# A change to a kernel

A Trainium2 kernel in Tile. Each change is traced through the code before it is run; then its result is given, and at the end why.

## The inputs

The reference program's inputs, by name, type and shape:

~~~text
x: float32 [4, 256, 256]
ctx_768: float32 [4, 4096, 192]
mask_BxS2_bf1: bool [4, 4096]
mask_BxS_bf1: bool [4, 256]
L0_xattn_Wq: float32 [256, 256]
L0_xattn_Wk: float32 [192, 256]
L0_xattn_Wv: float32 [192, 256]
L0_xattn_Wo: float32 [256, 256]
L0_attn_Wq: float32 [256, 512]
L0_attn_Wk: float32 [256, 512]
L0_attn_Wv: float32 [256, 512]
L0_attn_Wo: float32 [512, 256]
L0_ffn_gate_W: float32 [8, 256]
L0_ffn_gate_b: float32 [8]
L0_ffn_wi_W: float32 [1024, 256]
L0_ffn_wi_b: float32 [1024]
L0_ffn_wo_W: float32 [256, 1024]
L0_ffn_wo_b: float32 [256]
L0_ffn_lora_A: float32 [8, 4, 256]
L0_ffn_lora_B: float32 [8, 1024, 4]
L1_xattn_Wq: float32 [256, 128]
L1_xattn_Wk: float32 [192, 128]
L1_xattn_Wv: float32 [192, 256]
L1_xattn_W_film_in: float32 [256, 512]
L1_xattn_b_film_in: float32 [512]
L1_xattn_W_film_out: float32 [256, 512]
L1_xattn_b_film_out: float32 [512]
L1_xattn_g_norm_in: float32 [256]
L1_xattn_b_norm_in: float32 [256]
L1_xattn_g_norm_out: float32 [256]
L1_xattn_b_norm_out: float32 [256]
L1_xattn_g_ffn: float32 [256]
L1_xattn_b_ffn: float32 [256]
L1_xattn_W1: float32 [256, 1024]
L1_xattn_b1: float32 [1024]
L1_xattn_W2: float32 [1024, 256]
L1_xattn_b2: float32 [256]
L1_xattn_log_dt: float32 [256]
L1_xattn_A_re: float32 [256, 64]
L1_xattn_A_im: float32 [256, 64]
L1_xattn_C_re: float32 [256, 64]
L1_xattn_C_im: float32 [256, 64]
L1_xattn_D_skip: float32 [256]
L1_xattn_mod_gate: float32 []
L1_attn_Wq: float32 [256, 256]
L1_attn_bq: float32 [256]
L1_attn_Wk: float32 [256, 256]
L1_attn_bk: float32 [256]
L1_attn_Wv: float32 [256, 256]
L1_attn_bv: float32 [256]
L1_attn_Wp: float32 [256, 256]
L1_attn_bp: float32 [256]
L1_ffn_weight: float32 [256, 256]
L1_ffn_bias: float32 [256]
L1_ffn_delta_w: float32 [256, 8]
L1_ffn_delta_act: float32 [1]
~~~

## The kernel

This version passes the check below. Parts that the changes do not touch are left out, as marked.

~~~python
import math
from contextlib import ExitStack
from functools import partial
import numpy as np
import concourse.bass as bass
import concourse.tile as tile
from concourse import mybir
from concourse.masks import make_identity
F32 = mybir.dt.float32
BF16 = mybir.dt.bfloat16
I32 = mybir.dt.int32
U32 = mybir.dt.uint32
# ... lines 13 to 15 left out
AX = mybir.AxisListType
PSUM = bass.MemoryType.PSUM
P = 128
B, S, D = 4, 256, 256
NB = B * 2
G, DC = 4096, 192
GT = G // P
# ... lines 23 to 31 left out
def load(c, pool, name, shape, dt=F32):
# ... lines 33 to 40 left out
def load_k192(c, pool, name):
    n = c.a[name].shape[1]
    t = pool.tile([P, 2, n], F32, tag=name, name=name)
    c.nc.sync.dma_start(t[:, 0, :], c.a[name][0:P, :])
    c.nc.sync.dma_start(t[0:64, 1, :], c.a[name][P:DC, :])
    return t
# ... lines 47 to 78 left out
def to_channels(c, psum, out, src, n=NB, gain=None, bias=None):
    nc = c.nc
    for k in range(2):
        for i0 in range(0, n, 4):
            m = min(4, n - i0)
            ps = psum.tile([P, 512], F32, tag="mm", name="ps_t")
# ... lines 85 to 87 left out
            if gain is not None:
                nc.vector.tensor_scalar(dst, ps[:, : m * P], gain[:, k : k + 1], bias[:, k : k + 1], ALU.mult, ALU.add)
            elif (i0 // 4) % 2:
                nc.scalar.copy(dst, ps[:, : m * P])
            else:
                nc.vector.tensor_copy(dst, ps[:, : m * P])
def normed_channels(c, pool, psum):
    xnT = pool.tile([P, 2, B * S], F32, tag="xnT", name="xnT")
    with c.tc.tile_pool(name="norm", bufs=1) as tmp:
        xn = tmp.tile([P, NB, D], F32, tag="xn", name="xn")
        layernorm(c, tmp, xn, c.x)
        to_channels(c, psum, xnT, xn)
    return xnT
def attn_finish(c, pool, psum, o_ps, on):
    nc = c.nc
    o_sb = pool.tile([P, S], F32, tag="o_sb", name="o_sb")
    nc.scalar.copy(o_sb, o_ps)
    den = psum.tile([P, 512], F32, tag="mm", name="den")
    nc.tensor.matmul(den[:, :S], c.sel, o_sb, start=True, stop=True)
    rec = pool.tile([P, S], F32, tag="o_rec", name="o_rec")
    nc.vector.reciprocal(rec, den[:, :S])
    nc.vector.tensor_tensor(on, o_sb, rec, ALU.mult)
def add_projected(c, psum, b, ons, wo, bias=None):
    nc = c.nc
    n = len(ons)
    for tt in range(2):
        ps = psum.tile([P, 512], F32, tag="mm", name="ps_wo")
        for g in range(n):
            nc.tensor.matmul(
                ps[:, :D], ons[g][:, tt * P : (tt + 1) * P], wo[:, g, :], start=(g == 0), stop=(g == n - 1)
            )
        xi = c.x[:, 2 * b + tt, :]
        nc.vector.tensor_tensor(xi, ps[:, :D], xi, ALU.add)
        if bias is not None:
            nc.gpsimd.tensor_tensor(xi, xi, bias, ALU.add)
# ... lines 123 to 130 stand in the diff
    nc = c.nc
    mu = pool.tile([64, S], U8, tag="mu", name="mu")
    nc.sync.dma_start(mu, c.a["gmask"].rearrange("b (a k) -> (b a) k", k=S))
# ... lines 134 to 209 stand in the diff
                    w.wq[:, k, g * P : (g + 1) * P],
                    xnT[:, k, b * S : (b + 1) * S],
                    start=(k == 0),
                    stop=(k == 1),
# ... lines 214 to 320 stand in the diff
    for i in range(4):
        nc.tensor.transpose(ps[:, i * P : (i + 1) * P], cx[:, i, 0:P], c.ident)
    nc.vector.tensor_copy(out[:, 0, :], ps)
    ps = psum.tile([P, 512], F32, tag="mm", name="ps_c1")
    for i in range(4):
        nc.tensor.transpose(ps[0:64, i * P : (i + 1) * P], cx[:, i, P:DC], c.ident)
    nc.scalar.copy(out[0:64, 1, :], ps[0:64, :])
def with_maxima(c, psum, mexp, qz, qz2):
    nc = c.nc
    ps = psum.tile([P, 512], F32, tag="mm", name="ps_m")
    for tt in range(2):
        nc.tensor.transpose(ps[:, tt * P : (tt + 1) * P], mexp[:, tt, :], c.ident)
    for h in range(4):
        hs = slice(32 * h, 32 * h + 32)
        nc.vector.tensor_tensor(qz2[hs, h, :], ps[hs, :S], qz[hs, h, :], ALU.add)
def l0_attn_weights(c, pool):
    w = Ctx()
    w.wq = load_k(c, pool, "a0_wq")
    w.wk = load_k(c, pool, "a0_wk")
    w.wv = load_k(c, pool, "a0_wv")
    w.wo = load_k(c, pool, "a0_wo")
    w.decay = load(c, pool, "decay", [P, 2, S])
    return w
def l0_attn(c, w, beside):
    nc, tc = c.nc, c.tc
    with ExitStack() as es:
        one = es.enter_context(tc.tile_pool(name="a0_one", bufs=1))
        big = es.enter_context(tc.tile_pool(name="a0_big", bufs=3, space=PSUM))
        psum = es.enter_context(tc.tile_pool(name="a0_ps", bufs=3, space=PSUM))
        acc = es.enter_context(tc.tile_pool(name="a0_acc", bufs=2, space=PSUM))
        xnT = normed_channels(c, one, psum)
        two = es.enter_context(tc.tile_pool(name="a0_two", bufs=2))
        zs = []
        for i in range(2):
            z = one.tile([P, 3, 4, S], F32, tag=f"z{i}", name=f"z{i}")
            nc.gpsimd.memset(z, 0.0)
            zs.append(z)
# ... lines 358 to 361 left out
                ps = big.tile([P, 2, S], F32, tag="big", name="ps_s0")
# ... lines 363 to 365 left out
            ps = big.tile([P, 4, P], F32, tag="big", name="ps_s1")
# ... lines 367 to 370 left out
        for b in range(B):
# ... lines 372 to 375 left out
                    ps = psum.tile([P, 512], F32, tag="mm", name="ps_n")
# ... lines 377 to 386 left out
            for g in range(4):
# ... lines 388 to 391 left out
                for i, wt in enumerate((w.wq, w.wk)):
                    ps = psum.tile([P, 512], F32, tag="mm", name="ps_qk")
# ... lines 394 to 404 left out
                    for h in range(4):
                        hs = slice(32 * h, 32 * h + 32)
                        nc.gpsimd.tensor_copy(z[hs, i, h, :], t[hs, :])
                qt, kt = qk
                p0, p1 = masked_scores(kt, z[:, 0, :, :], 0, "p")
                u0, u1 = masked_scores(qt, z[:, 1, :, :], 1, "u")
                ps = acc.tile([P, 512], F32, tag="acc", name="ps_w")
                for h in range(4):
                    hs, hc = slice(32 * h, 32 * h + 32), slice(g * P + 32 * h, g * P + 32 * h + 32)
                    nc.tensor.matmul(ps[hs, 0:S], kn[:, 0, hc], p0[:, h, :], start=True, stop=False)
                    nc.tensor.matmul(ps[hs, P:S], kn[:, 1, hc], p1[:, h, :], start=False, stop=True)
                for h in range(4):
                    hs = slice(32 * h, 32 * h + 32)
                    nc.scalar.copy(z[hs, 2, h, :], ps[hs, 0:S])
                ps = psum.tile([P, 512], F32, tag="mm", name="ps_u")
# ... lines 420 to 428 left out
                ps = acc.tile([P, 512], F32, tag="acc", name="ps_o")
                for h in range(4):
                    hs, hc = slice(32 * h, 32 * h + 32), slice(g * P + 32 * h, g * P + 32 * h + 32)
# ... lines 432 to 439 left out
        for _ in beside:
# ... lines 441 to 445 left out
    w.wo = load_k(c, pool, "f0_wo")
# ... lines 447 to 452 left out
def l0_ffn(c, w):
    nc, tc = c.nc, c.tc
    with ExitStack() as es:
        one = es.enter_context(tc.tile_pool(name="f0_one", bufs=1))
        psum = es.enter_context(tc.tile_pool(name="f0_ps", bufs=6, space=PSUM))
        xnT = normed_channels(c, one, psum)
        two = es.enter_context(tc.tile_pool(name="f0_two", bufs=2))
        ps = psum.tile([P, NB, 40], F32, tag="mm", name="ps_g")
# ... lines 461 to 491 left out
        for half in range(2):
            ps = psum.tile([P, 512], F32, tag="mm", name="ps_kt")
# ... lines 494 to 496 left out
        for half in range(2):
            ts = slice(half * 512, (half + 1) * 512)
# ... lines 499 to 501 left out
                ps = psum.tile([P, 512], F32, tag="mm", name="ps_h")
# ... lines 503 to 507 left out
                ps = psum.tile([P, 512], F32, tag="mm", name="ps_o")
# ... lines 509 to 544 left out
def s4d_kernel(c, pool):
# ... lines 546 to 548 left out
    def new(name, shape=n2):
        return pool.tile(shape, F32, tag="s4_" + name, name="s4_" + name)
# ... lines 551 to 563 left out
    k, h, u, sn, cs = new("k"), new("h"), new("u"), new("sn"), new("cs")
# ... lines 565 to 604 left out
    for lev in range(8):
# ... lines 606 to 609 left out
        halves = [slice(0, 64), slice(64, 128)]
        cmul(
# ... lines 612 to 614 left out
            [p.unsqueeze(2).to_broadcast([P, 2, m, 64]) for p in zs[0]],
# ... lines 616 to 620 left out
        yield
    for j in range(2):
        for a in range(16):
            v.tensor_tensor(prod, low[:, j, :, :], high[:, j, a, :].unsqueeze(1).to_broadcast([P, 16, P]), ALU.mult)
            v.tensor_reduce(out[:, j, 16 * a : 16 * a + 16], prod, AX.X, ALU.add)
            yield
    v.tensor_tensor(out[:, :, 0], out[:, :, 0], skip, ALU.add)
    nc.sync.dma_start(c.kern, out)
# ... lines 629 to 635 stand in the diff
    nc, tc = c.nc, c.tc
    units = [(b, tt, h) for b in range(B) for tt in range(2) for h in range(4)]
    bad = c.keep.tile([1, 1], I32, tag="bad", name="bad")
    with ExitStack() as es:
        one = es.enter_context(tc.tile_pool(name="x1_one", bufs=1))
        big = es.enter_context(tc.tile_pool(name="x1_big", bufs=2, space=PSUM))
        psum = es.enter_context(tc.tile_pool(name="x1_ps", bufs=1, space=PSUM))
        pst = es.enter_context(tc.tile_pool(name="x1_pt", bufs=2, space=PSUM))
        acc = es.enter_context(tc.tile_pool(name="x1_acc", bufs=1, space=PSUM))
        keep = one.tile([P, NB], F32, tag="keep", name="keep")
        nc.vector.tensor_copy(keep, w.keep)
        xT = one.tile([P, 2, B * S], F32, tag="xT", name="xT")
        with tc.tile_pool(name="x1_xt", bufs=1) as tmp:
            xt = tmp.tile([P, NB, D], F32, tag="xt", name="xt")
            layernorm(c, tmp, xt, c.x)
            nc.sync.dma_start(c.xt, xt)
            to_channels(c, psum, xT, xt)
        two = es.enter_context(tc.tile_pool(name="x1_two", bufs=2))
        four = es.enter_context(tc.tile_pool(name="x1_four", bufs=4))
# ... lines 655 to 686 stand in the diff
                    nc.tensor.matmul(
                        ps[:, :S],
                        w.wq[:, k, h * P : (h + 1) * P],
                        xT[:, k, b * S : (b + 1) * S],
                        start=(k == 0),
                        stop=(k == 1),
                    )
                nc.vector.tensor_scalar(q[:, h, :], ps[:, :S], 32.0 ** -0.5, c.cols[:, 6:7], ALU.mult, ALU.add)
            return q
        qs, cxs = {}, {}
        def load_ctx(b):
            cxs[b] = []
            for c4 in range(4):
                t = four.tile([P, 8, DC], F32, tag="cx", name="cx")
                nc.sync.dma_start(
                    t, c.a["ctx"][b, c4 * 1024 : (c4 + 1) * 1024, :].rearrange("(n p) c -> p n c", p=P)
                )
                cxs[b].append(t)
        def scores(u):
            b, tt, h = units[u]
            sc = []
# ... lines 708 to 714 stand in the diff
                        kt[hs, h, c4 * 512 : (c4 + 1) * 512],
                        start=True,
                        stop=True,
                    )
                t = scs.tile([P, 2, 512], F32, tag="sc", name="sc")
                nc.scalar.copy(t, ps)
                sc.append(t)
            return sc
        def chosen(u, sc):
            b, tt, h = units[u]
            cand = two.tile([P, 32, 8], F32, tag="cand", name="cand")
            for n in range(32):
                c4, i = divmod(n, 8)
                nc.vector.max(cand[:, n, :], sc[c4][:, i // 4, (i % 4) * P : (i % 4 + 1) * P])
# ... lines 729 to 738 left out
            for c4 in range(4):
                t = ews.tile([P, 2, 512], F32, tag="e", name="e")
                nc.scalar.activation(t, sc[c4], AF.Exp, bias=neg[:, 0:1])
                nc.vector.scalar_tensor_tensor(t, sc[c4], top[:, 31:32], t, ALU.is_ge, ALU.mult)
                e.append(t)
            e32 = two.tile([P, 32], F32, tag="e32", name="e32")
            nc.scalar.activation(e32, top, AF.Exp, bias=neg[:, 0:1])
            for c4 in range(4):
                nc.scalar.activation(
                    sc[c4], sc[c4], AF.Sign, bias=neg[:, 1:2], accum_out=counts[:, u, c4 : c4 + 1]
                )
            r = two.tile([P, 1], F32, tag="r", name="r")
            nc.vector.tensor_reduce(r, e32, AX.X, ALU.add)
# ... lines 752 to 756 left out
        def gathered(b, tt, es):
            ps_c = acc.tile([P, 512], F32, tag="acc", name="ps_c")
            n = 0
            for c4 in range(4):
                for half in range(2):
                    ps = pst.tile([P, 512], F32, tag="pt", name="ps_w")
                    for i in range(4):
                        for h, (e, diag) in enumerate(es):
                            nc.tensor.matmul(
                                ps[:, i * P : (i + 1) * P],
                                e[c4][:, half, i * P : (i + 1) * P],
# ... lines 768 to 772 left out
                    nc.scalar.copy(wT, ps)
                    for i in range(4):
                        t, j = divmod(half * 16 + c4 * 4 + i, 8)
                        nc.tensor.matmul(
                            ps_c[:, :DC], wT[:, i * P : (i + 1) * P], cxs[b][t][:, j, :], start=(n == 0), stop=(n == 31)
                        )
                        n += 1
                yield
            o = two.tile([P, DC], F32, tag="o", name="o")
            nc.scalar.copy(o, ps_c[:, :DC])
            nc.sync.dma_start(c.cn[:, 2 * b + tt, :], o)
        for _ in keys(0):
            pass
        qs[0] = queries(0)
        load_ctx(0)
        sc = {0: scores(0), 1: scores(1)}
        group, late, more = [], iter(()), iter(())
# ... lines 790 to 801 stand in the diff
            if h == 3:
                for _ in late:
                    pass
                if tt == 0 and b > 0:
                    load_ctx(b)
                late = gathered(b, tt, group)
                group = []
        for _ in late:
            pass
        sums = one.tile([P, len(units)], F32, tag="sums", name="sums")
        nc.vector.tensor_reduce(sums, counts, AX.X, ALU.add)
        most = one.tile([P, 1], F32, tag="most", name="most")
        nc.vector.tensor_reduce(most, sums, AX.X, ALU.max)
        ps = psum.tile([P, 512], F32, tag="mm", name="ps_b")
        nc.tensor.transpose(ps[0:1, 0:P], most, c.ident)
        worst = one.tile([1, 1], F32, tag="worst", name="worst")
        nc.vector.tensor_reduce(worst, ps[0:1, 0:P], AX.X, ALU.max)
        nc.vector.tensor_scalar(worst, worst, 63.5 - G, None, ALU.is_gt)
# ... lines 820 to 823 left out
def l1_context_general(c):
    nc, tc = c.nc, c.tc
    w = Ctx()
    with ExitStack() as es:
        one = es.enter_context(tc.tile_pool(name="x1_one", bufs=1))
        big = es.enter_context(tc.tile_pool(name="x1_big", bufs=2, space=PSUM))
        psum = es.enter_context(tc.tile_pool(name="x1_ps", bufs=2, space=PSUM))
        acc = es.enter_context(tc.tile_pool(name="x1_acc", bufs=2, space=PSUM))
        w.wq = load_k(c, one, "x1_wq")
        w.wk = load_k192(c, one, "x1_wk")
        w.keep = load(c, one, "x1_keep", [P, NB], dt=U8)
        out = one.tile([P, NB, DC], F32, tag="cn", name="cn")
        xT = one.tile([P, 2, B * S], F32, tag="xT", name="xT")
        with tc.tile_pool(name="xg_xt", bufs=1) as tmp:
# ... lines 838 to 840 left out
        two = es.enter_context(tc.tile_pool(name="x1_two", bufs=2))
# ... lines 842 to 852 left out
            cx = two.tile([P, GT, DC], F32, tag="cx", name="cx")
# ... lines 854 to 859 left out
        def keys_queries(b, cx):
            kts = [one.tile([P, G], F32, tag=f"kt{g}", name=f"kt{g}") for g in range(2)]
            for ch in range(8):
                cs = slice(ch * 512, (ch + 1) * 512)
# ... lines 864 to 867 left out
                ctxT = two.tile([P, 2, 512], F32, tag="ctxT", name="ctxT")
                ctx_channels(c, psum, ctxT, cx[:, ch * 4 : (ch + 1) * 4, :])
                for g in range(2):
                    gs = slice(g * P, (g + 1) * P)
                    ps = psum.tile([P, 512], F32, tag="mm", name="ps_k")
# ... lines 873 to 875 left out
            for g in range(2):
                ps = psum.tile([P, 512], F32, tag="mm", name="ps_q")
# ... lines 878 to 885 left out
                for j in range(2):
                    hs = slice(64 * j, 64 * j + 32)
# ... lines 888 to 890 left out
        cxs, kts = {0: load_ctx(0)}, {}
        def scores(u):
# ... lines 893 to 897 left out
            sc = two.tile([P, G], F32, tag="sc", name="sc")
            for c2 in range(4):
                ps = big.tile([P, 2, 512], F32, tag="big", name="ps_s")
                for j in range(2):
                    ch = 2 * c2 + j
# ... lines 903 to 911 left out
        def chosen(u, sc):
            b, tt, h = units[u]
            top = two.tile([P, 32], F32, tag="top", name="top")
            wk = two.tile([P, G], F32, tag="wk", name="wk")
# ... lines 916 to 935 left out
            ps_c = acc.tile([P, 512], F32, tag="acc", name="ps_c")
            for n0 in range(0, GT, 4):
                ps = psum.tile([P, 512], F32, tag="mm", name="ps_w")
# ... lines 939 to 955 left out
        sc = scores(0)
        late = None
        for u in range(len(units)):
            nxt = scores(u + 1) if u + 1 < len(units) else None
            got = chosen(u, sc)
            if late:
                late()
            late = partial(gathered, u, *got)
# ... lines 964 to 968 left out
    w.wv = load_k192(c, pool, "x1_wv")
# ... lines 970 to 982 left out
def l1_ssm(c, w):
    nc, tc = c.nc, c.tc
    with ExitStack() as es:
        one = es.enter_context(tc.tile_pool(name="s1_one", bufs=1))
        two = es.enter_context(tc.tile_pool(name="s1_two", bufs=2))
        psum = es.enter_context(tc.tile_pool(name="s1_ps", bufs=8, space=PSUM))
# ... lines 989 to 998 left out
        for k in range(2):
            ks = slice(k * P, (k + 1) * P)
            for half in range(2):
                ts = slice(half * 512, (half + 1) * 512)
                ps = psum.tile([P, 512], F32, tag="mm", name="ps_v")
# ... lines 1004 to 1010 left out
            ps = psum.tile([P, 512], F32, tag="mm", name="ps_f")
# ... lines 1012 to 1029 left out
            ps = psum.tile([P, 512], F32, tag="mm", name="ps_kt")
# ... lines 1031 to 1035 left out
            ps = psum.tile([P, 2, D], F32, tag="mm", name="ps_kh")
# ... lines 1037 to 1043 left out
        for f in range(2):
            for b in range(0, B, 2):
                pss = []
                for s in range(2):
                    ps = psum.tile([P, 2, D], F32, tag="mm", name="ps_xh")
# ... lines 1049 to 1054 left out
                kc, ks = (kh[:, f, s, :].unsqueeze(1).to_broadcast([P, 2, D]) for s in range(2))
# ... lines 1056 to 1063 left out
                ps = psum.tile([P, 2, D], F32, tag="mm", name="ps_y")
# ... lines 1065 to 1081 left out
        to_channels(c, psum, hT, xi, gain=w.gf, bias=w.bf)
        for half in range(2):
            ts = slice(half * 512, (half + 1) * 512)
            gT = two.tile([P, 8, 512], F32, tag="gT", name="gT")
            for j in range(8):
                ps = psum.tile([P, 512], F32, tag="mm", name="ps_h")
# ... lines 1088 to 1094 left out
                ps = psum.tile([P, 512], F32, tag="mm", name="ps_o")
# ... lines 1096 to 1111 left out
    w.wv = load_k(c, pool, "a1_wv")
# ... lines 1113 to 1118 left out
def l1_attn(c, w):
    nc, tc = c.nc, c.tc
    with ExitStack() as es:
        one = es.enter_context(tc.tile_pool(name="a1_one", bufs=1))
        big = es.enter_context(tc.tile_pool(name="a1_big", bufs=3, space=PSUM))
        psum = es.enter_context(tc.tile_pool(name="a1_ps", bufs=3, space=PSUM))
        acc = es.enter_context(tc.tile_pool(name="a1_acc", bufs=2, space=PSUM))
        xnT = normed_channels(c, one, psum)
        two = es.enter_context(tc.tile_pool(name="a1_two", bufs=2))
        nc.vector.tensor_scalar(w.qkb[:, 2, :], w.qkb[:, 2, :], c.cols[:, 5:6], None, ALU.add)
        qzs, mexps, vs = [], [], []
# ... lines 1130 to 1139 left out
        def values(b):
            for tt in range(2):
                ps = psum.tile([P, 512], F32, tag="mm", name="ps_v")
                for k in range(2):
                    nc.tensor.matmul(
                        ps[:, :D],
                        xnT[:, k, b * S + tt * P : b * S + (tt + 1) * P],
                        w.wv[:, k, :],
                        start=(k == 0),
                        stop=(k == 1),
                    )
                nc.vector.tensor_tensor(
                    vs[b % 2][:, tt, :, 0:16],
                    ps[:, :D].rearrange("p (h d) -> p h d", d=16),
                    w.bv.rearrange("p (h d) -> p h d", d=16),
                    ALU.add,
                )
# ... lines 1157 to 1160 left out
                ps = psum.tile([P, 512], F32, tag="mm", name="ps_qk")
# ... lines 1162 to 1173 left out
        def scored(u):
# ... lines 1175 to 1178 left out
            kt = two.tile([P, S], F32, tag="kt", name="kt")
            nc.gpsimd.tensor_tensor(kt, *rotated(b, g, 1), ALU.add)
            t0, t1 = rotated(b, g, 0)
            for h in range(4):
                hs = slice(32 * h, 32 * h + 32)
# ... lines 1184 to 1188 left out
                    ps = big.tile([P, heads, n], F32, tag="big", name="ps_n")
# ... lines 1190 to 1199 left out
        def weighted(u, kt):
            b, g = divmod(u, 4)
            qz = qzs[u % 2][:, 1, :, :]
            cm = w.causal[:, 2, :].unsqueeze(1)
            e0 = two.tile([P, 4, S], F32, tag="e0", name="e0")
            for hp in range(0, 4, 2):
                ps = big.tile([P, 2, S], F32, tag="big", name="ps_s0")
                nc.tensor.matmul(ps, kt[:, 0:P], qz[:, hp : hp + 2, :], start=True, stop=False)
                nc.tensor.matmul(ps[:, :, 0:P], c.ident, cm.to_broadcast([P, 2, P]), start=False, stop=True)
                nc.scalar.activation(e0[:, hp : hp + 2, :], ps, AF.Exp, scale=0.25)
            e1 = two.tile([P, 4, P], F32, tag="e1", name="e1")
            ps = big.tile([P, 4, P], F32, tag="big", name="ps_s1")
            nc.tensor.matmul(ps, kt[:, P:S], qz[:, :, P:S], start=True, stop=False)
            nc.tensor.matmul(ps, c.ident, cm.to_broadcast([P, 4, P]), start=False, stop=True)
            nc.scalar.activation(e1, ps, AF.Exp, scale=0.25)
            o_ps = acc.tile([P, 512], F32, tag="acc", name="o_ps")
            v = vs[b % 2]
            for h in range(4):
                hs = slice(32 * h, 32 * h + 32)
                nc.tensor.matmul(o_ps[hs, 0:S], v[:, 0, 4 * g + h, :], e0[:, h, :], start=True, stop=False)
                nc.tensor.matmul(o_ps[hs, P:S], v[:, 1, 4 * g + h, :], e1[:, h, :], start=False, stop=True)
            on = two.tile([P, S], F32, tag=f"on{g}", name=f"on{g}")
            attn_finish(c, two, psum, o_ps[:, :S], on)
            return on
        kt = scored(0)
        ons = []
        for u in range(16):
            nxt = scored(u + 1) if u + 1 < 16 else None
            ons.append(weighted(u, kt))
            kt = nxt
            if u % 4 == 3:
                add_projected(c, psum, u // 4, ons, w.wp, w.bp)
                ons = []
# ... lines 1233 to 1252 left out
def mxfp4(c, pool, x, n, factor):
    v = c.nc.vector
    shape = [P, n, 32]
# ... lines 1256 to 1258 left out
    v.tensor_reduce(scale, x, AX.X, ALU.max, apply_absolute_value=True)
# ... lines 1260 to 1271 left out
def l1_ffn(c, w, out):
    nc, tc = c.nc, c.tc
    with ExitStack() as es:
        one = es.enter_context(tc.tile_pool(name="f1_one", bufs=1))
        psum = es.enter_context(tc.tile_pool(name="f1_ps", bufs=4, space=PSUM))
# ... lines 1277 to 1279 left out
        to_channels(c, psum, wT, w.w, n=2)
        xn = one.tile([P, NB, D], F32, tag="xn", name="xn")
        layernorm(c, one, xn, c.x)
        xnT = one.tile([P, 2, B * S], F32, tag="xnT", name="xnT")
        for i0 in range(0, NB, 4):
            xs = xn[:, i0 : i0 + 4, :]
            mxfp4(
                c, one, xs.rearrange("p j (n k) -> p (j n) k", k=32), 32, factor[:, 16:17].to_broadcast([P, 32])
            )
            to_channels(c, psum, xnT[:, :, i0 * P : (i0 + 4) * P], xs, n=4)
        for i in range(NB):
            x = c.x[:, i, :]
            nc.gpsimd.tensor_tensor(x, x, w.b, ALU.add)
            ps = psum.tile([P, 512], F32, tag="mm", name="ps_o")
            for k in range(2):
                nc.tensor.matmul(
                    ps[:, :D], xnT[:, k, i * P : (i + 1) * P], wT[:, k, :], start=(k == 0), stop=(k == 1)
# ... lines 1297 to 1299 left out
def program(tc, a, out):
# ... lines 1301 to 1303 left out
    with ExitStack() as es:
# ... lines 1305 to 1313 left out
        dram = es.enter_context(tc.tile_pool(name="dram", bufs=1, space=bass.MemoryType.DRAM))
        c.mrow = dram.tile([B, G], F32, tag="mrow", name="mrow")
        c.kern = dram.tile([P, 2, S], F32, tag="kern", name="kern")
        c.xt = dram.tile([P, NB, D], F32, tag="xt", name="xt")
        c.cn = dram.tile([P, NB, DC], F32, tag="cn", name="cn")
# ... lines 1319 to 1326 stand in the diff
                l0_attn(c, w_a0, s4d_kernel(c, pool))
        with tc.tile_pool(name="x1_keep", bufs=1) as keep:
            c.keep = keep
            with tc.tile_pool(name="w_x1", bufs=1) as pool:
                w = l1_context_weights(c, pool)
# ... lines 1332 to 1335 left out
            with tc.tile_pool(name="w_s1", bufs=1) as pool:
# ... lines 1337 to 1341 left out
def _pad_cols(w, heads, width, to):
    k = w.shape[0]
    o = np.zeros((k, heads, to), np.float32)
    o[:, :, :width] = w.reshape(k, heads, width)
    return o.reshape(k, heads * to)
def _arrays(i):
    f = np.float32
    r = np.arange(P) % 32
    cols = np.zeros((P, 8), f)
    cols[:, 0] = r == 16
    cols[:, 1] = -(r == 17).astype(f)
    cols[:, 2] = np.where(r == 16, 1.0, np.where(r == 17, BIG, 0.0))
    cols[:, 3] = r == 17
    cols[:, 4] = np.where(np.arange(P) % 64 == 32, BIG, 0.0)
    cols[:, 5] = r == 16
    cols[:, 6] = np.arange(P) % 64 == 32
    sel = np.zeros((P, P), f)
    for m in range(P):
        sel[m // 32 * 32 + 16, m] = 1.0
    e = np.arange(S)[None, :] - np.arange(P)[:, None]
    decay = np.where(e >= 0, GAMMA ** np.maximum(e, 0).astype(np.float64), 0.0)
    ang = np.arange(S)[:, None] * (2 * np.arange(S)[None, :] + 1) * np.pi / (2 * S)
    swap = np.arange(D) ^ 1
    qk = [(i[f"L1_attn_W{n}"], i[f"L1_attn_b{n}"]) for n in "qk"]
    qk = [(wt[:, p], bs[p]) for wt, bs in qk for p in (slice(None), swap)]
    turn = np.arange(S)[None, :] / 10000.0 ** (np.arange(16) // 2 * 2.0 / 16)[:, None]
    rope = np.zeros((4, 32, 2, S))
    rope[:, :16, 0] = np.cos(turn)
    rope[:, :16, 1] = np.sin(turn) * np.where(np.arange(16) % 2, 1.0, -1.0)[:, None]
    rope[:, 16, 0] = 1.0
# ... lines 1372 to 1383 stand in the diff
        "x0_wq": _pad_cols(i["L0_xattn_Wq"], 16, 16, 32),
        "x0_wk": i["L0_xattn_Wk"],
        "x0_wv": i["L0_xattn_Wv"],
        "x0_wo": _pad_cols(i["L0_xattn_Wo"].T, 16, 16, 32).T,
# ... lines 1388 to 1392 left out
        "x1_mod": i["L1_xattn_mod_gate"].reshape(1),
# ... lines 1394 to 1401 left out
        "x1_gf": i["L1_xattn_g_ffn"].reshape(2, P).T,
        "x1_bf": i["L1_xattn_b_ffn"].reshape(2, P).T,
        "x1_w1": i["L1_xattn_W1"],
        "x1_b1": i["L1_xattn_b1"].reshape(8, P).T,
        "x1_w2": i["L1_xattn_W2"],
        "x1_b2": i["L1_xattn_b2"],
        "dft": np.concatenate([np.cos(ang), np.sin(ang)], 1).astype(f),
        "idft": (np.concatenate([np.cos(ang.T), np.sin(ang.T)]) / S).astype(f),
# ... lines 1410 to 1413 left out
        "a1_qkb": np.stack([_pad_cols(bs[None], 16, 16, 32).reshape(4, P).T for _, bs in qk], 1),
# ... lines 1415 to 1418 left out
        "rope": rope.reshape(P, 2, S).astype(f),
# ... lines 1420 to 1459 left out
~~~

## The check

Each version is built for the chip and then run in the instruction-level simulator with its race detector on. The run must end, and the outputs must be finite and agree with the reference within bounds. A version can fail by a data race, a semaphore race, a deadlock, NaN or inf, wrong values, a read of memory that it has not written, or a refusal by the build. The simulator fills memory that was never written with NaN and refuses most reads of bytes that still belong to an earlier tile. Tile gives a tile its slot at its first write; tiles of one tag take their slots in the order in which the code first writes them, while other ready work may be reordered; a deadlock over slots is found when the kernel is built.

## Change 1, to the kernel above

~~~diff
--- before.py
+++ after.py
@@ -123,8 +123,8 @@
 def l0_xattn_weights(c, pool):
     w = Ctx()
     w.wq = load_k(c, pool, "x0_wq")
-    w.wk = load_k192(c, pool, "x0_wk")
-    w.wv = load_k192(c, pool, "x0_wv")
+    w.wk = load_kk(c, pool, "x0_wk")
+    w.wv = load_kk(c, pool, "x0_wv")
     w.wo = load_k(c, pool, "x0_wo")
     return w
 def mask_rows(c, pool):
@@ -134,76 +134,98 @@
     mf = pool.tile([64, S], F32, tag="mf", name="mf")
     nc.vector.tensor_scalar(mf, mu, 1.0, BIG, ALU.subtract, ALU.mult)
     nc.sync.dma_start(c.mrow.rearrange("b (a k) -> (b a) k", k=S), mf)
+def context_keys(c, pool, b, c4, queue=None):
+    t = pool.tile([P, 1536], F32, tag="ctxT", name="ctxT")
+    (queue or c.nc.sync).dma_start(t, c.a["ctxT"][b, c4])
+    return t
+def load_kk(c, pool, name):
+    n = c.a[name].shape[1]
+    t = pool.tile([P, 2, n], F32, tag=name, name=name)
+    c.nc.sync.dma_start(t[:, 0, :], c.a[name][0:P, :])
+    for i in range(2):
+        c.nc.sync.dma_start(t[64 * i : 64 * i + 64, 1, :], c.a[name][P:DC, :])
+    return t
 def l0_xattn(c, w):
     nc, tc = c.nc, c.tc
     W = 17
+    LEAD = 18
     with ExitStack() as es:
         one = es.enter_context(tc.tile_pool(name="x0_one", bufs=1))
-        big = es.enter_context(tc.tile_pool(name="x0_big", bufs=3, space=PSUM))
+        ring = es.enter_context(tc.tile_pool(name="x0_ring", bufs=7, space=PSUM))
         acc = es.enter_context(tc.tile_pool(name="x0_acc", bufs=1, space=PSUM))
-        psum = es.enter_context(tc.tile_pool(name="x0_ps", bufs=1, space=PSUM))
-        mask_rows(c, one)
-        xnT = normed_channels(c, one, psum)
         two = es.enter_context(tc.tile_pool(name="x0_two", bufs=2))
+        def bank(name):
+            return ring.tile([P, 512], F32, tag="mm", name=name)
         kts, vs, mexps = [], [], []
-        for i in range(4):
-            kt = one.tile([P, G], F32, tag=f"kt{i}", name=f"kt{i}")
-            nc.gpsimd.memset(kt, 0.0)
-            for h in range(4):
-                nc.sync.dma_start(kt[32 * h + 16 : 32 * h + 17, :], c.a["ones"].unsqueeze(0))
+        for i in range(2):
+            kt = one.tile([P, 2, G], F32, tag=f"kt{i}", name=f"kt{i}")
             kts.append(kt)
-        for i in range(2):
             v = one.tile([P, GT * 8 * W + 16], F32, tag=f"v{i}", name=f"v{i}")
-            nc.gpsimd.memset(v, 1.0)
             vs.append(v)
             m = one.tile([P, 2, P], F32, tag=f"mexp{i}", name=f"mexp{i}")
-            nc.gpsimd.memset(m, 0.0)
             mexps.append(m)
-        def context(b, c2):
-            cs = slice(c2 * 1024, (c2 + 1) * 1024)
-            t = two.tile([P, 2, 1024], F32, tag="ctxT", name="ctxT")
-            nc.sync.dma_start(t[:, 0, :], c.a["ctxT"][b, 0:P, cs])
-            nc.sync.dma_start(t[0:64, 1, :], c.a["ctxT"][b, P:DC, cs])
-            return t
+        for j in range(2):
+            nc.gpsimd.memset(kts[0][:, j, :], 1.0)
+        def mask(b, gp):
+            for i in range(2):
+                nc.sync.dma_start(kts[gp][17:P:32, i, :], c.mrow[b].partition_broadcast(4))
         def keys(b, gp):
             gs = slice(gp * P, (gp + 1) * P)
-            for i in range(2):
-                for h in range(4):
-                    r = 32 * h + 17
-                    nc.sync.dma_start(kts[2 * gp + i][r : r + 1, :], c.mrow[b : b + 1, :])
-            for c2 in range(4):
-                ctxT = context(b, c2)
-                ps = big.tile([P, 2, 512], F32, tag="big", name="ps_k")
-                for j in range(2):
-                    cs = slice(j * 512, (j + 1) * 512)
-                    nc.tensor.matmul(ps[:, j, :], w.wk[:, 0, gs], ctxT[:, 0, cs], start=True, stop=False)
-                    nc.tensor.matmul(ps[:, j, :], w.wk[0:64, 1, gs], ctxT[0:64, 1, cs], start=False, stop=True)
-                ks = two.tile([P, 1024], F32, tag="ks", name="ks")
-                nc.scalar.copy(ks, ps.rearrange("p j n -> p (j n)"))
+            for c4 in range(4):
+                ctxT = context_keys(c, two, b, c4)
+                pss = [bank("ps_k0"), bank("ps_k1")]
+                for j, ps in enumerate(pss):
+                    nc.tensor.matmul(ps, w.wk[:, 0, gs], ctxT[:, j * 512 : (j + 1) * 512], start=True, stop=False)
+                for j, ps in enumerate(pss):
+                    hs = slice(64 * j, 64 * j + 64)
+                    nc.tensor.matmul(ps, w.wk[hs, 1, gs], ctxT[hs, 1024:1536], start=False, stop=True)
+                ks = two.tile([P, 2, 512], F32, tag="ks", name="ks")
+                for j, ps in enumerate(pss):
+                    nc.scalar.copy(ks[:, j, :], ps)
                 for i in range(2):
-                    kt = kts[2 * gp + i]
-                    for h in range(4):
-                        r = 64 * i + 16 * h
-                        nc.sync.dma_start(
-                            kt[32 * h : 32 * h + 16, c2 * 1024 : (c2 + 1) * 1024], ks[r : r + 16, :]
-                        )
+                    nc.sync.dma_start(
+                        kts[gp].rearrange("(h r) i n -> h r i n", r=32)[:, 0:16, i, c4 * 1024 : (c4 + 1) * 1024],
+                        ks[64 * i : 64 * i + 64].rearrange("(h r) j n -> h r (j n)", r=16),
+                    )
                 yield
         def values(b, gp):
             v = vs[gp]
             gs = slice(gp * P, (gp + 1) * P)
-            for c2 in range(4):
-                ctxT = context(b, c2)
-                ps = big.tile([P, 8, P], F32, tag="big", name="ps_v")
-                for i in range(8):
+            for c4 in range(4):
+                ctxT = context_keys(c, two, b, c4)
+                pss = [bank("ps_v0"), bank("ps_v1")]
+                for i in range(4):
                     ks = slice(i * P, (i + 1) * P)
-                    nc.tensor.matmul(ps[:, i, :], ctxT[:, 0, ks], w.wv[:, 0, gs], start=True, stop=False)
-                    nc.tensor.matmul(ps[:, i, :], ctxT[0:64, 1, ks], w.wv[0:64, 1, gs], start=False, stop=True)
-                o = v[:, c2 * 64 * W : (c2 + 1) * 64 * W].rearrange("p (n d) -> p n d", d=W)
-                nc.scalar.copy(o[:, :, 0:16], ps.rearrange("p n (h d) -> p (n h) d", d=16))
+                    for j, ps in enumerate(pss):
+                        k0 = j * 512 + i * P
+                        nc.tensor.matmul(ps[:, ks], ctxT[:, k0 : k0 + P], w.wv[:, 0, gs], start=True, stop=False)
+                    for j, ps in enumerate(pss):
+                        hs = slice(64 * j, 64 * j + 64)
+                        nc.tensor.matmul(
+                            ps[:, ks],
+                            ctxT[hs, 1024 + i * P : 1024 + (i + 1) * P],
+                            w.wv[hs, 1, gs],
+                            start=False,
+                            stop=True,
+                        )
+                for j, ps in enumerate(pss):
+                    n0 = (8 * c4 + 4 * j) * 8
+                    o = v[:, n0 * W : (n0 + 32) * W].rearrange("p (n d) -> p n d", d=W)
+                    nc.scalar.copy(o[:, :, 0:16], ps.rearrange("p (n d) -> p n d", d=16))
                 yield
+        mask_rows(c, one)
+        mask(0, 0)
+        xnT = normed_channels(c, one, ring)
+        for v, m in zip(vs, mexps):
+            nc.vector.memset(v[:, 0 : GT * 8 * W].rearrange("p (n d) -> p n d", d=W)[:, :, 16], 1.0)
+            nc.vector.memset(v[:, GT * 8 * W :], 1.0)
+            nc.vector.memset(m, 0.0)
+        for j in range(2):
+            nc.vector.memset(kts[1][:, j, :], 1.0)
+        qas, qbs, mxs = {}, {}, {}
         def queries(u):
             b, g = divmod(u, 4)
-            ps = psum.tile([P, 512], F32, tag="mm", name="ps_q")
+            ps = bank("ps_q")
             for k in range(2):
                 nc.tensor.matmul(
                     ps[:, :S],
@@ -214,107 +236,123 @@
                 )
             q = two.tile([P, S], F32, tag="qa", name="qa")
             nc.vector.tensor_scalar(q, ps[:, :S], 0.25, c.cols[:, 3:4], ALU.mult, ALU.add)
-            return q
-        def maxima(u, out):
-            q, kt = queries(u), kts[u % 4]
-            mx = two.tile([P, 2, 4, 8], F32, tag="mx", name="mx")
-            for tt in range(2):
-                for ch in range(8):
-                    for hp in range(2):
-                        ps = big.tile([P, 2, 512], F32, tag="big", name="ps_a")
-                        for j in range(2):
-                            hs = slice(32 * (2 * hp + j), 32 * (2 * hp + j) + 32)
-                            nc.tensor.matmul(
-                                ps[:, j, :],
-                                q[hs, tt * P : (tt + 1) * P],
-                                kt[hs, ch * 512 : (ch + 1) * 512],
-                                start=True,
-                                stop=True,
-                            )
-                        nc.vector.tensor_reduce(mx[:, tt, 2 * hp : 2 * hp + 2, ch], ps, AX.X, ALU.max)
-                        yield
+            qas[u] = q
+            mxs[u] = two.tile([P, 2, 4, 8], F32, tag="mx", name="mx")
+        def with_largest(u):
             mexp = mexps[u % 2]
             nc.vector.tensor_reduce(
-                mexp.rearrange("p t (h r) -> p t h r", r=32)[:, :, :, 16], mx, AX.X, ALU.max, negate=True
+                mexp.rearrange("p t (h r) -> p t h r", r=32)[:, :, :, 16], mxs.pop(u), AX.X, ALU.max, negate=True
             )
-            ps = psum.tile([P, 512], F32, tag="mm", name="ps_m")
+            ps = bank("ps_m")
             for tt in range(2):
                 nc.tensor.transpose(ps[:, tt * P : (tt + 1) * P], mexp[:, tt, :], c.ident)
             qb = two.tile([P, S], F32, tag="qb", name="qb")
-            nc.vector.tensor_tensor(qb, ps[:, :S], q, ALU.add)
-            out.append(qb)
-        def weighted(u, qb, out):
+            nc.vector.tensor_tensor(qb, ps[:, :S], qas.pop(u), ALU.add)
+            qbs[u] = qb
+        o_pss, late = {}, []
+        def sums(k):
+            if not late:
+                return
+            u, n, ew = late.pop(0)
             b, g = divmod(u, 4)
-            kt, v = kts[g], vs[g // 2]
-            o_ps = acc.tile([P, 512], F32, tag="o", name="o_ps")
-            late = None
-            def sums(kp, es):
-                for k in range(2):
-                    for h in range(4):
-                        n = 2 * kp + k
-                        c0 = (n * 8 + 4 * (g % 2) + h) * W
-                        nc.tensor.matmul(
-                            o_ps[32 * h : 32 * h + 32, :S],
-                            v[:, c0 : c0 + 32],
-                            es[h // 2][:, h % 2, k, :],
-                            start=(n == 0),
-                            stop=(n == GT - 1),
-                        )
-            for kp in range(GT // 2):
-                es = []
-                for hp in range(2):
-                    ps = big.tile([P, 2, 2, S], F32, tag="big", name="ps_s")
-                    for k in range(2):
-                        for j in range(2):
-                            hs = slice(32 * (2 * hp + j), 32 * (2 * hp + j) + 32)
-                            nc.tensor.matmul(
-                                ps[:, j, k, :],
-                                kt[hs, (2 * kp + k) * P : (2 * kp + k + 1) * P],
-                                qb[hs, :],
-                                start=True,
-                                stop=True,
-                            )
-                    e = two.tile([P, 2, 2, S], F32, tag=f"e{hp}", name=f"e{hp}")
-                    nc.scalar.activation(e, ps, AF.Exp)
-                    es.append(e)
-                    if hp == 0:
-                        yield
-                if late:
-                    sums(*late)
-                late = (kp, es)
-                yield
-            sums(*late)
-            out.append(o_ps)
-        def spread(steps, every):
-            for s in steps:
-                for _ in s:
-                    yield
-                    for _ in range(every - 1):
-                        yield
-        def drain(steps):
-            while steps:
-                steps = [s for s in steps if next(s, steps) is not steps]
-        got, ons = [], []
-        drain([keys(0, 0)])
-        drain([values(0, 0)])
-        drain([maxima(0, got)])
-        for u in range(16):
-            qb = got.pop()
-            outs = []
-            steps = [weighted(u, qb, outs)]
-            nb, ngp = divmod(u // 2 + 1, 2)
-            if nb < B:
-                steps.append(spread([(keys, values)[u % 2](nb, ngp)], 8))
-            if u + 1 < 16:
-                steps.append(maxima(u + 1, got))
-            drain(steps)
+            if n == 0:
+                o_pss[u] = acc.tile([P, 512], F32, tag="o", name="o_ps")
+            for h in range(4):
+                c0 = (n * 8 + 4 * (g % 2) + h) * W
+                nc.tensor.matmul(
+                    o_pss[u][32 * h : 32 * h + 32, :S],
+                    vs[g // 2][:, c0 : c0 + 32],
+                    ew[h][:, n % 2, :],
+                    start=(n == 0),
+                    stop=(n == GT - 1),
+                )
+            if n == GT - 1:
+                finish(u)
+        ons = []
+        def finish(u):
             b, g = divmod(u, 4)
-            on = two.tile([P, S], F32, tag=f"on{g}", name=f"on{g}")
-            attn_finish(c, two, psum, outs[0][:, :S], on)
+            on = one.tile([P, S], F32, tag=f"on{g}", name=f"on{g}")
+            attn_finish(c, two, ring, o_pss.pop(u)[:, :S], on)
             ons.append(on)
             if g == 3:
-                add_projected(c, psum, b, ons, w.wo)
-                ons = []
+                add_projected(c, ring, b, ons, w.wo)
+                ons.clear()
+        def step(s, a):
+            ew = {}
+            for hp in range(2):
+                work = []
+                ts, ta = {}, {}
+                for j in range(2):
+                    if s:
+                        ts[2 * hp + j] = bank("ps_s")
+                    if a:
+                        ta[2 - 2 * hp + j] = bank("ps_a")
+                def weigh(k):
+                    u, kp = s
+                    for h, ps in ts.items():
+                        hs = slice(32 * h, 32 * h + 32)
+                        ks = slice((2 * kp + k) * P, (2 * kp + k + 1) * P)
+                        nc.tensor.matmul(
+                            ps[:, k * S : (k + 1) * S],
+                            kts[u % 4 // 2][hs, u % 2, ks],
+                            qbs[u][hs, :],
+                            start=True,
+                            stop=True,
+                        )
+                if s:
+                    weigh(0)
+                if a:
+                    u, tt, ch = a
+                    for h, ps in ta.items():
+                        hs = slice(32 * h, 32 * h + 32)
+                        nc.tensor.matmul(
+                            ps,
+                            qas[u][hs, tt * P : (tt + 1) * P],
+                            kts[u % 4 // 2][hs, u % 2, ch * 512 : (ch + 1) * 512],
+                            start=True,
+                            stop=True,
+                        )
+                if s:
+                    weigh(1)
+                    for h, ps in ts.items():
+                        e = two.tile([P, 2, S], F32, tag=f"e{h}", name=f"e{h}")
+                        nc.scalar.activation(e, ps.rearrange("p (k n) -> p k n", k=2), AF.Exp)
+                        ew[h] = e
+                if a:
+                    for h, ps in ta.items():
+                        nc.vector.tensor_reduce(mxs[u][:, tt, h, ch : ch + 1], ps, AX.X, ALU.max)
+                sums(hp)
+            if s:
+                late.extend((s[0], 2 * s[1] + k, ew) for k in range(2))
+        n = 16 * 16
+        projections = {}
+        for u in range(14):
+            nb, ngp = divmod(u // 2 + 1, 2)
+            projections[u] = (keys, values)[u % 2](nb, ngp), nb, ngp
+        first_keys, first_values = keys(0, 0), values(0, 0)
+        queries(0)
+        for t in range(-LEAD, n):
+            if t < 0:
+                i = t + LEAD
+                if i < 16 and i % 4 == 0:
+                    next(first_keys, None)
+                if i % 4 == 2 or i == 17:
+                    next(first_values, None)
+            u, kp = divmod(t, 16)
+            ua, ka = divmod(t + LEAD, 16)
+            if ua < 16 and ka == 0 and ua > 0:
+                queries(ua)
+            step((u, kp) if t >= 0 else None, (ua, ka % 2, ka // 2) if ua < 16 else None)
+            if ua < 16 and ka == 15:
+                with_largest(ua)
+            if u in projections:
+                steps, nb, ngp = projections[u]
+                if kp == 0 and u % 2 == 0:
+                    mask(nb, ngp)
+                if kp % 3 == 0:
+                    next(steps, None)
+        for _ in range(2):
+            sums(0)
 def ctx_channels(c, psum, out, cx):
     nc = c.nc
     ps = psum.tile([P, 512], F32, tag="mm", name="ps_c0")
@@ -629,7 +667,7 @@
 def l1_context_weights(c, pool):
     w = Ctx()
     w.wq = load_k(c, pool, "x1_wq2")
-    w.wk = load_k192(c, pool, "x1_wku")
+    w.wk = load_kk(c, pool, "x1_wku")
     w.keep = load(c, pool, "x1_keep", [P, NB], dt=U8)
     return w
 def l1_context(c, w):
@@ -655,32 +693,34 @@
         scs = es.enter_context(tc.tile_pool(name="x1_sc", bufs=8))
         ews = es.enter_context(tc.tile_pool(name="x1_e", bufs=16))
         kt = one.tile([P, 4, G // 2], F32, tag="kt", name="kt")
+        for h in range(4):
+            for r in (32, 96):
+                nc.gpsimd.memset(kt[r : r + 32, h, :], 0.0)
         counts = one.tile([P, len(units), 4], F32, tag="counts", name="counts")
         def keys(b):
             for half in range(2):
-                for h in range(4):
-                    r = 64 * half + 32
+                r = 64 * half + 32
+                mrow = c.mrow[b : b + 1, half * (G // 2) : (half + 1) * (G // 2)]
+                nc.sync.dma_start(kt[r : r + 1, :, :], mrow.unsqueeze(1).to_broadcast([1, 4, G // 2]))
+            for c4 in range(4):
+                ctxT = context_keys(c, two, b, c4)
+                pss = [pst.tile([P, 512], F32, tag="pt", name=f"ps_k{j}") for j in range(2)]
+                for j, ps in enumerate(pss):
+                    nc.tensor.matmul(ps, w.wk[:, 0, :], ctxT[:, j * 512 : (j + 1) * 512], start=True, stop=False)
+                for j, ps in enumerate(pss):
+                    hs = slice(64 * j, 64 * j + 64)
+                    nc.tensor.matmul(ps, w.wk[hs, 1, :], ctxT[hs, 1024:1536], start=False, stop=True)
+                half, k0 = divmod(c4 * 1024, G // 2)
+                for j, ps in enumerate(pss):
+                    ks = two.tile([P, 512], F32, tag="ks", name="ks")
+                    nc.scalar.copy(ks, ps)
                     nc.sync.dma_start(
-                        kt[r : r + 1, h, :], c.mrow[b : b + 1, half * (G // 2) : (half + 1) * (G // 2)]
-                    )
-            for ch in range(8):
-                cs = slice(ch * 512, (ch + 1) * 512)
-                ctxT = two.tile([P, 2, 512], F32, tag="ctxT", name="ctxT")
-                nc.sync.dma_start(ctxT[:, 0, :], c.a["ctxT"][b, 0:P, cs])
-                nc.sync.dma_start(ctxT[0:64, 1, :], c.a["ctxT"][b, P:DC, cs])
-                ps = psum.tile([P, 512], F32, tag="mm", name="ps_k")
-                nc.tensor.matmul(ps, w.wk[:, 0, :], ctxT[:, 0, :], start=True, stop=False)
-                nc.tensor.matmul(ps, w.wk[0:64, 1, :], ctxT[0:64, 1, :], start=False, stop=True)
-                ks = two.tile([P, 512], F32, tag="ks", name="ks")
-                nc.scalar.copy(ks, ps)
-                half, k0 = divmod(ch * 512, G // 2)
-                for h in range(4):
-                    nc.sync.dma_start(
-                        kt[64 * half : 64 * half + 32, h, k0 : k0 + 512], ks[32 * h : 32 * h + 32, :]
+                        kt.rearrange("(a r) h n -> a h r n", r=64)[half, :, 0:32, k0 + j * 512 : k0 + (j + 1) * 512],
+                        ks.rearrange("(h r) n -> h r n", r=32),
                     )
                 yield
         def queries(b):
-            q = two.tile([P, 4, S], F32, tag="q", name="q")
+            q = one.tile([P, 4, S], F32, tag="q", name="q")
             for h in range(4):
                 ps = psum.tile([P, 512], F32, tag="mm", name="ps_q")
                 for k in range(2):
@@ -708,7 +748,7 @@
             for c4 in range(4):
                 ps = big.tile([P, 2, 512], F32, tag="big", name="ps_s")
                 for half in range(2):
-                    hs = slice(64 * half, 64 * half + 33)
+                    hs = slice(64 * half, 64 * half + 64)
                     nc.tensor.matmul(
                         ps[:, half, :],
                         qs[b][hs, h, tt * P : (tt + 1) * P],
@@ -790,12 +830,13 @@
         for u, (b, tt, h) in enumerate(units):
             group.append(chosen(u, sc.pop(u)))
             if u + 2 < len(units):
-                for _ in more if (u + 2) % 8 == 0 else ():
-                    pass
+                if (u + 2) % 8 == 0:
+                    for _ in more:
+                        pass
+                    qs[(u + 2) // 8] = queries((u + 2) // 8)
                 sc[u + 2] = scores(u + 2)
             if u % 8 == 5 and b + 1 < B:
                 more = keys(b + 1)
-                qs[b + 1] = queries(b + 1)
             for _ in range(4):
                 next(more, None)
             next(late, None)
@@ -1319,8 +1360,8 @@
         with tc.tile_pool(name="w_a0", bufs=1) as pool_a0:
             with tc.tile_pool(name="w_x0", bufs=1, side="right") as pool:
                 w = l0_xattn_weights(c, pool)
+                l0_xattn(c, w)
                 w_a0 = l0_attn_weights(c, pool_a0)
-                l0_xattn(c, w)
             pool_f0 = es.enter_context(ExitStack())
             w_f0 = l0_ffn_weights(c, pool_f0.enter_context(tc.tile_pool(name="w_f0", bufs=1, side="right")))
             with tc.tile_pool(name="s4", bufs=1, side="right") as pool:
@@ -1372,12 +1413,15 @@
     causal = np.zeros((P, 3, P), f)
     causal[:, 1] = -BIG * np.triu(np.ones((P, P)), 1)
     causal[:, 2] = causal[:, 1].T
+    ctxT = i["ctx_768"].transpose(0, 2, 1).reshape(B, DC, 4, 2, 512)
+    ctxT = np.concatenate(
+        [ctxT[:, 0:P].transpose(0, 2, 1, 3, 4).reshape(B, 4, P, 1024), ctxT[:, P:].transpose(0, 2, 3, 1, 4).reshape(B, 4, P, 512)], 3
+    )
     wq1 = _pad_cols(i["L1_xattn_Wq"], 4, 32, 64).reshape(D, 4, 64)
     return {
         "x": i["x"],
         "ctx": i["ctx_768"],
-        "ctxT": i["ctx_768"].transpose(0, 2, 1),
-        "ones": np.ones(G, f),
+        "ctxT": ctxT,
         "gmask": i["mask_BxS2_bf1"].view(np.uint8),
         "cols": cols,
         "sel": sel,
~~~

### Trace

1. Hunks in order.
- `l0_xattn_weights`: `x0_wk` and `x0_wv` load through the new `load_kk`, with rows 128:192 in both partition halves of slot 1.
- New `context_keys`: one DMA into `[P, 1536]`, tag `ctxT`.
- `l0_xattn`: PSUM becomes `ring` (7 banks, tag `mm`) plus `acc` (1). The keys are two tiles `[P, 2, G]` set to 1.0. `mask` writes `kts[gp][17:P:32, i, :]`. `keys` scatters with one DMA per `i` through rearranged views. `values` uses two banks.
- `maxima` and `weighted` are replaced by `step`, `sums`, `finish` and one loop over `t` from -18 to 255.
- `l1_context`: `load_kk`, memsets of `kt`, a broadcast mask DMA, a rearranged scatter of `ks`, `q` moved to pool `one`, contraction 33 widened to 64 rows, `queries` moved later.
- `program`: the `a0` weights load after `l0_xattn`.
- Host: `ctxT` repacked to `[B, 4, P, 1536]`, `ones` removed.

2. Host layout. Columns 0:1024 hold channels 0:128 as (j, 512). Columns 1024:1536 come from `[B, 4, 2, 64, 512]`, so partition 64j+r holds channel 128+r for key half j. The matmul reads `w.wk[hs, 1, gs]` against `ctxT[hs, 1024:1536]` with `hs = slice(64 * j, 64 * j + 64)`, and `load_kk` filled both halves. The indices agree. The two row tiles write `ps_k0` and `ps_k1`, separate tiles and so separate banks.

3. `values` accumulation. Per bank and per `i`, one `start=True` matmul is followed by its `start=False` partner before the next `i` starts in that bank. No group is cleared while open. `n0 = (8*c4 + 4*j)*8` reaches 224 for c4=3, j=1; the end is 256*17 = 4352 = `GT * 8 * W`. The memsets cover column 16 and the 16-element tail.

4. The layer-0 key scatter. Which partitions does the destination `kts[gp].rearrange("(h r) i n -> h r i n", r=32)[:, 0:16, i, ...]` reach? The row of `kts` is 2*4096 = 8192 elements. The pattern is `[[32*8192, 4], [8192, 16], [1, 1024]]`: dim 0 steps 32 partitions and dim 1 steps one whole partition. The source `"(h r) j n -> h r (j n)"` with r=16 is `[[16*1024, 4], [1024, 16], [1, 1024]]`; its first two dims are contiguous. The destination's are not, since 16 rows are taken from every 32.

5. The Trainium skill, "DMA: Bandwidth & Descriptors", states that an SBUF-side DMA pattern takes its partition from dim 0 only. Later steps of whole partitions are applied inside that partition's row, so the data lands in unrelated SBUF bytes. It says such a DMA builds and runs, and that the compiler rejects only the plain transposed form. Here dim 1 steps 32 KiB fifteen times: 480 KiB along one partition, beyond the 224 KiB that exist. The removed code issued one DMA per head, `kt[32 * h : 32 * h + 16, ...]`, which kept partitions on dim 0. The new DMA is not a valid way to fill rows 32h..32h+15. It is issued at t=-18 by the first `next(first_keys, None)`. The builder's own check of this pattern is not among the printed lines.

6. The layer-1 scatter. The row of `kt` is 4*2048 = 8192 elements. `"(a r) h n -> a h r n"` indexed `[half, :, 0:32, ...]` gives `[[2048, 4], [8192, 32], [1, 512]]`. Dim 0 is now `h`, a step of a quarter row inside the partition, and the partition step sits in dim 1. This puts a free dim in front of the partition dim, the transposed form that the same page names as rejected by the compiler (NCC_IBIR661/662). The source is `[[32*512, 4], [512, 32], [1, 512]]`, and the destination is illegal. This is a defect of the pattern itself, on every schedule, and it is met when the kernel is built.

7. `mask`. `kts[gp][17:P:32, i, :]` selects partitions 17, 49, 81, 113 on dim 0 with a repeated DRAM source, which a source may do. `mask_rows(c, one)` writes `c.mrow` before `mask(0, 0)` in program order. Rows 18..31 now hold 1.0 in place of 0. They meet `q` rows that are zero: padded `x0_wq` columns, with `cols[:, 3]` set only at r=17. The product is zero.

8. Prologue timing. `first_keys` advances at i=0, 4, 8, 12. The maxima read `ch = ka // 2`, so ka=0..3 need c4=0 and ka=4 needs ch=2, c4=1, written at i=4. `first_values` advances at i=2, 6, 10, 14 and is exhausted at 17. At i=16, ua=1: `queries(1)` runs after `with_largest(0)` at i=15.

9. Steady timing. `keys` for the next group runs during even u at kp=0, 3, 6, 9, after `step`. For u=0 the target is `kts[1]`. Unit 2 maxima start at t=14, after kp=9. For u=2 the target is `kts[0]`; unit 1's last score read was at t=31, before `mask(1, 0)` at t=32. `values` for odd u=3 overwrites `vs[0]`, last read by unit 1's `sums` at t=32. Those orders hold.

10. Slots. `sums` pops two entries per step, so `e{h}` of step t is read during step t+1. With `bufs=2`, step t+1 uses the other slot and step t+2 follows those reads. `o_ps` for u+1 is written at t=16(u+2-1)+1, after `finish(u)` copied the previous one at t=16(u+1). A half-step holds four ring tiles and `finish` adds one, or three at `g == 3`, within 7. `on{g}` in `one` is read by `add_projected` before the next batch rewrites it.

11. Rest of layer 1. `hs` spans 64 rows; rows 33..63 and 97..127 are zeroed by the memsets at r=32 and 96, and the mask DMA then rewrites rows 32 and 96. `q` in `one` is rewritten at u+2=8, after `scores(7)` was emitted at u=5. `keys(b + 1)` starts at u%8=5 after `scores(7)`. Both `pt` slots are taken and freed inside one `keys` trip, while `gathered` yields only after copying its own bank.

12. Space. Layer 0 keys stay at 64 KiB. In layer 1, `ctxT` grows from 4 to 6 KiB per slot (+4), `q` drops a 4 KiB slot, and `wk` is unchanged. The net growth is nil.

13. Weighing. The scheduling, slot and accumulation changes close. The faults are the DMA patterns of steps 5 and 6, which move partitions on a later dim; step 6 has no partition step on dim 0 at all. A refusal at build comes before any run. Should the patterns get through, an out-of-bounds access or wrong keys would follow, and a pass needs both patterns to be read as flat addresses. The forecast is a refusal by the build.

Verdict before the run: the build refuses it (chance of passing: 12 in 100).

### Result

The version deadlocked.

~~~text
DeadlockException: Deadlock detected!
Tile cx_16141 (needed by I-16142, InstDMACopy from kernel.py::741) is waiting for a slot of tag 'cx' (without tag= or offset=, a tile's tag is its name) of pool 'x1_four' (bufs=4); all of that tag's slots are held by cx_14598, cx_14600, cx_14602, cx_14604.
Tile ps_q_15391 (needed by I-15392, InstMatmult from kernel.py::727) is waiting for a slot of tag 'mm' of pool 'x1_ps' (bufs=1); all of that tag's slots are held by ps_q_15387.
Tile q_15386 (needed by I-15390, InstTensorScalarPtr from kernel.py::734) is waiting for a slot of tag 'q' (without tag= or offset=, a tile's tag is its name) of pool 'x1_one' (bufs=1); all of that tag's slots are held by q_14581.
Tile e_15171 (needed by I-15172, InstActivation from kernel.py::781) is waiting for a slot of tag 'e' (without tag= or offset=, a tile's tag is its name) of pool 'x1_e' (bufs=16); all of that tag's slots are held by e_14692, e_14695, e_14698, e_14779, e_14782, e_14785, e_14866, e_14869, e_14872, e_14953, e_14956, e_14959, e_15037, e_15040, e_15043, e_15046.
Tile sc_15198 (needed by I-15199, InstTensorCopy from kernel.py::760) is waiting for a slot of tag 'sc' (without tag= or offset=, a tile's tag is its name) of pool 'x1_sc' (bufs=8); all of that tag's slots are held by sc_14977, sc_14982, sc_14987, sc_14992, sc_15064, sc_15069, sc_15074, sc_15079.
Tile ps_s_15205 (needed by I-15206, InstMatmult from kernel.py::752) is waiting for a slot of tag 'big' of pool 'x1_big' (bufs=2); all of that tag's slots are held by ps_s_15195, ps_s_15200.
Tile ks_15253 (needed by I-15254, InstTensorCopy from kernel.py::716) is waiting for a slot of tag 'ks' (without tag= or offset=, a tile's tag is its name) of pool 'x1_two' (bufs=2); all of that tag's slots are held by ks_15239, ks_15242.
Tile ps_k0_15261 (needed by I-15263, InstMatmult from kernel.py::709) is waiting for a slot of tag 'pt' of pool 'x1_pt' (bufs=2); all of that tag's slots are held by ps_k0_15247, ps_k1_15248.
[cut]
~~~

## Trying a fix

The printed part of the message, which is cut, closes a cycle in `l1_context`. Unit 5's `e_15171` finds 12 tiles of units 0 to 3 (`c4` 1 to 3) and unit 4's four. Trip `c4=1` of `gathered` would free four, but takes tag `pt`. At u=5 `next(more, None)` puts all four `keys(1)` trips into `pt` before `next(late, None)`. Their scatters into `kt` wait for `scores(7)`, whose `sc_15198` needs the slots that unit 5's unfinished `chosen` holds. `ks_15253` and `ps_k0_15261` therefore stick. Moving `ps_k` from `mm` to `pt` set this off. A repair has to put trip `c4=1` ahead of the keys in `pt`; swapping the two advances does so, without a ninth bank.

~~~diff
--- before.py
+++ after.py
@@ -838,7 +838,7 @@
             if u % 8 == 5 and b + 1 < B:
                 more = keys(b + 1)
+            next(late, None)
             for _ in range(4):
                 next(more, None)
-            next(late, None)
             if h == 3:
                 for _ in late:
~~~

At u=5 trip `c4=1` now frees four `e` slots, unit 5 finishes, `scores(7)` runs, and the keys drain `pt` before trip `c4=2` needs it at u=6. `queries` then gets its single `q` slot. The same order holds for each later batch, and no space is added. The risk left is the rearranged scatter of steps 5 and 6, which the deadlock may have hidden, and order effects of the left-out lines. A pass is more likely than not. Chance of passing: 74 in 100.

The patched version was refused by the build.

~~~text
ValueError: I-223: the build refuses the DMA traced at kernel.py:186. Dim 1 of its source access pattern on ks_220, [[16384, 4], [1024, 16], [1, 1024]] ([step, count] in elements), steps 1 partition, but only dim 0's step may select partitions of SB. Step partitions in dim 0 only: reorder the other side of the copy instead, or issue one DMA for each step of dim 1.
  line 1502, in kernel: r = run_bass_kernel_spmd(nc, [arrays], core_ids=[0])
~~~

### A second try, on top of the first

The slot deadlock no longer shows, and the refusal that it hid now does. It is the fault of step 5, though the message names the source: `ks_220` in `[[16384, 4], [1024, 16], [1, 1024]]` has rows of 2*512 = 1024 elements, so dim 0 steps 16 partitions and dim 1 steps one. The destination in `kts[gp]` likewise steps one row of 8192 on dim 1. Each side holds `h` and `r` apart, both walking partitions, so reordering the other side cannot cure it. The `kt` scatter of layer 1 (step 6) makes the same slip. A repair has to give each DMA one partition run on dim 0: one DMA per `h`, 16 rows in layer 0 and 32 in layer 1, over the whole column range of each scatter.

~~~diff
--- before.py
+++ after.py
@@ -184,8 +184,10 @@
                     nc.scalar.copy(ks[:, j, :], ps)
                 for i in range(2):
-                    nc.sync.dma_start(
-                        kts[gp].rearrange("(h r) i n -> h r i n", r=32)[:, 0:16, i, c4 * 1024 : (c4 + 1) * 1024],
-                        ks[64 * i : 64 * i + 64].rearrange("(h r) j n -> h r (j n)", r=16),
-                    )
+                    for h in range(4):
+                        r = 64 * i + 16 * h
+                        nc.sync.dma_start(
+                            kts[gp][32 * h : 32 * h + 16, i, c4 * 1024 : (c4 + 1) * 1024],
+                            ks[r : r + 16].rearrange("p j n -> p (j n)"),
+                        )
                 yield
         def values(b, gp):
@@ -715,8 +717,9 @@
                     ks = two.tile([P, 512], F32, tag="ks", name="ks")
                     nc.scalar.copy(ks, ps)
-                    nc.sync.dma_start(
-                        kt.rearrange("(a r) h n -> a h r n", r=64)[half, :, 0:32, k0 + j * 512 : k0 + (j + 1) * 512],
-                        ks.rearrange("(h r) n -> h r n", r=32),
-                    )
+                    for h in range(4):
+                        nc.sync.dma_start(
+                            kt[64 * half : 64 * half + 32, h, k0 + j * 512 : k0 + (j + 1) * 512],
+                            ks[32 * h : 32 * h + 32, :],
+                        )
                 yield
         def queries(b):
~~~

Both sides of every scatter now step one partition on dim 0 and run along the row after it, with the same rows and columns as before. Each layer-0 trip issues eight DMAs in place of two, each layer-1 trip eight in place of two; no slot or byte is added. The mask DMAs step partitions on dim 0 alone. The risk left is a numeric or race fault not yet reached, since neither earlier result got as far as values. A pass is likely. Chance of passing: 80 in 100.

The patched version passed the check.

The pass confirms the swap and the single-run scatters together. The refusal named only the layer-0 DMA, so no run tested the layer-1 scatter alone, and the patched version was not run on a chip. The words "A repair has to" say too much in both tries: keeping `ps_k` out of tag `pt` would break the printed chain too, and the message itself offers one DMA for each step of dim 1, which in layer 0 is one per `r`. The patch cures both faults for the check. It gives up the one-DMA scatters, a part of the change, and sets the keys behind one trip of `gathered` in `pt`. The banks in pairs and the row tiles stay.

## Why change 1 failed

The rule is the check's own: tiles of one tag are first written in code order, so a trip that frees slots must not queue behind tiles that need those slots freed. Before the change `ps_k` stood in `psum`, tag `mm`, which the printed `gathered` does not take. The second rule, from the Trainium skill, "DMA: Bandwidth & Descriptors", is that a DMA's SBUF side selects partitions by dim 0 only. One DMA per head had kept to it.

On a chip. The build stops while the instructions are being ordered, so no program exists and nothing reaches a chip.

The trace in hindsight. Step 11 went wrong: "Both `pt` slots are taken and freed inside one `keys` trip". It assumed that `nc.scalar.copy(ks, ps)` can always run. The copy needs a `ks` slot, freed only by a DMA into `kt`, which `scores(7)` still has to read. Step 1 did not list the move from `mm` to `pt`, and no step counted `x1_e` (16) or `x1_sc` (8). Step 13's "The scheduling, slot and accumulation changes close" is therefore false.

Step 5 found the layer-0 fault, and the refusal after the first try bears it out, though the deadlock was reported first. Step 6 forecast a refusal of the layer-1 scatter, which no message named.

To carry over. When a tile moves into a tag that another interleaved generator also uses, follow what frees each of its slots through every full pool. Check whether that chain needs a tile of the same tag that the code writes later.
